# A change to a kernel

A Trainium2 kernel in raw Bass for eight cores. Each change is traced through the code before it is run; then its result is given, and at the end why.

## The inputs

From the reference program:

~~~python
kernel_name = 'mk_macaron_d1_jaxref_1024_852b52'
def setup_inputs(seed: int = 0):
    np.random.seed(seed)
    _w = jnp.asarray
    def _L0_attn_setup():
        import jax, jax.numpy as jnp
        import numpy as np
        N_HEAD = 16
        LATENT = 32
        def _rotate_half(x):
            xe = x[..., ::2]
            xo = x[..., 1::2]
            return jnp.stack((-xo, xe), axis=-1).reshape(x.shape)
        def _rope_tables(T, latent_dim, dtype):
            inv_freq = 1.0 / 10000.0 ** (jnp.arange(0, latent_dim, 2, dtype=jnp.float32) / latent_dim)
            t = jnp.arange(T, dtype=jnp.float32)
            freqs = jnp.outer(t, inv_freq)
            cos = jnp.repeat(jnp.cos(freqs), 2, axis=-1)[:, :latent_dim]
            sin = jnp.repeat(jnp.sin(freqs), 2, axis=-1)[:, :latent_dim]
            return (cos.astype(dtype), sin.astype(dtype))
        key = jax.random.key(seed)
        ks = jax.random.split(key, 14)
        C = 1024
        hd = C // N_HEAD
        L = LATENT
        s = 0.02
        return {'x': jax.random.normal(ks[0], (4, 2048, C), jnp.float32), 'c_attn_w': jax.random.normal(ks[1], (3 * C, C), jnp.float32) * s, 'c_attn_b': jnp.zeros((3 * C,), jnp.float32), 'q2l_w': jax.random.normal(ks[2], (L, hd), jnp.float32) * s, 'q2l_b': jnp.zeros((L,), jnp.float32), 'kv2l_w': jax.random.normal(ks[3], (L, hd), jnp.float32) * s, 'kv2l_b': jnp.zeros((L,), jnp.float32), 'l2o_w': jax.random.normal(ks[4], (hd, L), jnp.float32) * s, 'l2o_b': jnp.zeros((hd,), jnp.float32), 'wqk_w': jax.random.normal(ks[5], (L, L), jnp.float32) * s, 'wqk_b': jnp.zeros((L,), jnp.float32), 'cproj_w': jax.random.normal(ks[6], (C, C), jnp.float32) * s, 'cproj_b': jnp.zeros((C,), jnp.float32)}
    _L0_attn_in = _L0_attn_setup()
    def _L0_ffn_setup():
        import jax, jax.numpy as jnp
        import numpy as np
        R = 64
        key = jax.random.key(seed)
        k1, k2, k3 = jax.random.split(key, 3)
        B, S, D_IN, D_OUT = (8, 4096, 1024, 1024)
        x = jax.random.normal(k1, (B, S, D_IN), dtype=jnp.float32)
        weight = jax.random.normal(k2, (D_OUT, D_IN), dtype=jnp.float32) * (1.0 / np.sqrt(D_IN))
        disha = jax.random.normal(k3, (R, D_OUT), dtype=jnp.float32) * 0.01
        return {'x': x, 'weight': weight, 'disha': disha}
    _L0_ffn_in = _L0_ffn_setup()
    _d = {
        "L0_attn_x": _L0_attn_in["x"],
        "L0_attn_c_attn_w": _L0_attn_in["c_attn_w"],
        "L0_attn_c_attn_b": _L0_attn_in["c_attn_b"],
        "L0_attn_q2l_w": _L0_attn_in["q2l_w"],
        "L0_attn_q2l_b": _L0_attn_in["q2l_b"],
        "L0_attn_kv2l_w": _L0_attn_in["kv2l_w"],
        "L0_attn_kv2l_b": _L0_attn_in["kv2l_b"],
        "L0_attn_l2o_w": _L0_attn_in["l2o_w"],
        "L0_attn_l2o_b": _L0_attn_in["l2o_b"],
        "L0_attn_wqk_w": _L0_attn_in["wqk_w"],
        "L0_attn_wqk_b": _L0_attn_in["wqk_b"],
        "L0_attn_cproj_w": _L0_attn_in["cproj_w"],
        "L0_attn_cproj_b": _L0_attn_in["cproj_b"],
        "L0_ffn_weight": _L0_ffn_in["weight"],
        "L0_ffn_disha": _L0_ffn_in["disha"],
    }
    _x0 = _d["L0_attn_x"]
    _d["L0_attn_x"] = jax.random.normal(jax.random.fold_in(jax.random.key(seed), 1), (32, 2048, 1024), dtype=_x0.dtype)
    del _x0
    return _d
~~~

## The kernel

This version passes the check below. Parts that the changes do not touch are left out, as marked.

~~~python
import math
import numpy as np
import ml_dtypes
import contextlib
import concourse.bass as bass
import concourse.mybir as mybir
from concourse.bass_utils import run_bass_kernel_spmd
F32 = mybir.dt.float32
BF16 = mybir.dt.bfloat16
AF = mybir.ActivationFunctionType
ALU = mybir.AluOpType
AX = mybir.AxisListType
BF = ml_dtypes.bfloat16
N_CORES = 8
D = 1024
LAT = 32
T = 512
NXA = 6
NXC = 6
NX = NXA + NXC
NKV = 5
ISQL = 1.0 / math.sqrt(LAT)
EPS = 1e-5
class Counts:
    def __init__(self, known=None):
        self.known = known
        self.total = {}
        self.marks = {}
        self.seen = {}
        self.sems = {}
    def up(self, sem, key, by=1):
        self.total[sem] = self.total.get(sem, 0) + by
        self.marks[sem, key] = self.total[sem]
        return self.sems[sem], by
    def at(self, sem, key):
        return 1 if self.known is None else self.known.marks[sem, key]
    def wait_ge(self, eng, who, sem, key):
        v = self.at(sem, key)
        if self.known is not None and self.seen.get((who, sem), 0) < v:
            self.seen[who, sem] = v
            eng.wait_ge(self.sems[sem], v)
def _host_consts(seq):
    a = np.arange(0, LAT, 2, dtype=np.float32) / np.float32(LAT)
    inv = (np.float32(1.0) / (np.float32(10000.0) ** a)).astype(np.float32)
    t = np.arange(seq, dtype=np.float32)
    freqs = np.outer(t, inv).astype(np.float32)
    cos = np.repeat(np.cos(freqs), 2, axis=1)[:, :LAT]
    sin = np.repeat(np.sin(freqs), 2, axis=1)[:, :LAT]
    sgn = np.where(np.arange(LAT) % 2 == 0, 1.0, -1.0).astype(np.float32)
    cos4 = np.ascontiguousarray(np.tile(cos.T, (4, 1)))
    sin4 = np.ascontiguousarray(np.tile((sin * sgn[None, :]).T, (4, 1)))
    causal = (np.arange(128)[:, None] <= np.arange(128)[None, :]).astype(np.float32)
    ident = np.eye(128, dtype=np.float32)
    swap = ident[np.arange(128) ^ 1]
    headsum = np.zeros((128, 32), np.float32)
    for r in range(4):
        headsum[32 * r:32 * r + 32, r] = 1.0
    pick = np.zeros((128, 128), np.float32)
    pick[0] = 1.0
    pick[32] = 1.0
    consts = np.concatenate([causal, ident, swap, np.ones((128, 128), np.float32), pick, headsum], axis=1)
    return dict(cos4=cos4.astype(BF), sin4=sin4.astype(BF), consts=consts.astype(BF))
SEMS = (["pe_done", "dve_done", "act_done", "pool_done", "const_in", "small_in", "disha_in",
         "cpb_in", "rope_in", "xt_in"]
        + ["me_in%d" % i for i in range(8)]
        + ["xin%d" % i for i in range(NX)] + ["out%d" % i for i in range(NX)])
def build_program(bpc, seq):
    counted = Counts()
    _lay_down(bpc, seq, counted)
    final = Counts(counted)
    return _lay_down(bpc, seq, final)
def _ahead(n):
    o = [("st1", 0), ("st1", 1), ("F1", 0, 0), ("F1", 0, 1), ("st2", 0), ("F1", 1, 0), ("F1", 1, 1),
         ("ap2", 0), ("st1", 2), ("st2", 1), ("F1", 2, 0), ("T2", 0), ("F1", 2, 1), ("ap2", 1), ("st1", 3),
         ("st2", 2), ("F1", 3, 0), ("T2", 1), ("F1", 3, 1), ("ap2", 2), ("st2", 3)]
    if n == 0:
        o += [("T2", 2), ("ap2", 3), ("T2", 3)]
        for m in range(8):
            o += [("fold", m), ("QK", m)] + ([("R", m - 1)] if m > 0 else [])
            o += [("NQ",)] if m == 5 else []
        o += [("fold", 8), ("R", 7), ("fold", 9), ("NK",), ("fold", 10), ("MB",), ("fold", 11)]
        o += [("V", j) for j in range(4)] + [("fold", f) for f in range(12, 16)] + [("ceff",)]
    else:
        o += [("V", 0), ("T2", 2), ("ap2", 3), ("V", 1), ("T2", 3)]
        o += [("QK", 0), ("QK", 1), ("R", 0), ("QK", 2), ("R", 1), ("QK", 3), ("R", 2), ("QK", 4), ("R", 3),
              ("QK", 5), ("R", 4), ("NQ",), ("QK", 6), ("R", 5), ("QK", 7), ("R", 6), ("V", 2), ("R", 7), ("V", 3),
              ("NK",), ("MB",)]
    return [(k[0], n) + k[1:] for k in o]
def _behind(n):
    o = [("CP", 0, 0), ("CP", 0, 1), ("st3", 0), ("CP", 1, 0), ("CP", 1, 1), ("ap3", 0), ("st3", 1),
         ("CP", 2, 0), ("T3", 0), ("CP", 2, 1), ("ap3", 1), ("st3", 2), ("F2", 0, 0), ("T3", 1), ("F2", 0, 1),
         ("CP", 3, 0), ("CP", 3, 1), ("ap3", 2), ("st3", 3), ("F2", 1, 0), ("T3", 2), ("F2", 1, 1), ("ap3", 3),
         ("F2", 2, 0), ("T3", 3), ("F2", 2, 1), ("F2", 3, 0), ("F2", 3, 1)]
    return [(k[0], n) + k[1:] for k in o]
COST = {"F1": 8, "QK": 8, "V": 8, "F2": 8, "CP": 5, "R": 3, "T2": 4, "T3": 4, "NQ": 1, "NK": 1}
PARTS = {"F1": 4, "QK": 4, "V": 4, "F2": 4, "CP": 2}
def _split(o):
    out = []
    for k in o:
        n = PARTS.get(k[0], 1)
        out += [("part", k, p, n) for p in range(n - 1)] + [k]
    return out
def _share(k):
    u = k[1] if k[0] == "part" else k
    return COST.get(u[0], 0) / PARTS.get(u[0], 1)
def _cost(o):
    return sum(_share(k) for k in o)
def _weave(a, c):
    ta, tc = max(sum(COST.get(k[0], 0) for k in a), 1), max(sum(COST.get(k[0], 0) for k in c), 1)
    o, da, dc = [], 0, 0
    a, c = list(a), list(c)
    while a or c:
        if a and (not c or da / ta <= dc / tc):
            k = a.pop(0)
            da += COST.get(k[0], 0)
        else:
            k = c.pop(0)
            dc += COST.get(k[0], 0)
        o.append(k)
    return o
def _behind_of(s, nt, ns):
    if s == ns:
        return [ns - 1]
    if nt < 3:
        return [s - 1] if s >= 1 else []
    t = s % nt
    late = [] if t == 0 else [s - 2, s - 1] if t == nt - 1 else [s - 2]
    return [n for n in late if n >= 0]
def _plan(s, bpc, seq):
    nt = seq // T
    ns = bpc * nt
    behind = [k for n in (_behind_of(s, nt, ns) if s >= 0 else []) for k in _behind(n)]
    fill = _split(_weave(_ahead(s + 1) if s + 1 < ns else [], behind))
    if not 0 <= s < ns:
        return fill
    t = s % nt
    n = 4 * t + 4
    wide = [0.85 + 1.71 * (1 - max(0, c - 4 * t) / 4) for c in range(n)] * 4
    total, span = _cost(fill), sum(wide)
    o = [("S", s, 0)]
    done, i, past = 0, 0, 0
    def take(upto, most):
        nonlocal done, i
        first = done
        while i < len(fill) and done - first < most and done + _share(fill[i]) / 2 <= upto:
            done += _share(fill[i])
            o.append(fill[i])
            i += 1
    take(6, 6)
    for c in range(4 * n):
        past += wide[c] / (0.98 if behind else 0.94)
        if c + 1 < 4 * n:
            o.append(("S", s, c + 1))
        if c % n >= 4 * t or c % n == 0:
            take(total * past / span, 4)
        o.append(("PV", s, c))
        if c % n == n - 1:
            o.append(("end", s, c // n))
        if c + 1 < 4 * n:
            take(total * past / span, 999)
        if c % n == 0 and c > 0:
            o.append(("ymul", s, c // n - 1))
    o += fill[i:]
    o.append(("ymul", s, 3))
    return o
def _lay_down(bpc, seq, K):
    NT = seq // T
    NS = bpc * NT
    NSUB = 4 * NS
    nc = bass.Bass("TRN2", target_bir_lowering=False)
    def dram(name, shape, dt=F32, kind="ExternalInput"):
        return nc.dram_tensor(name, shape, dt, kind=kind).ap()
    d_x = dram("x", [bpc, seq, D])
    d_xT = dram("xT", [bpc, D, seq])
    d_out = dram("out", [bpc, seq, D], kind="ExternalOutput")
    d_wattn = dram("w_attn", [3 * D, D])
    d_cpT = dram("cprojT", [D, D])
    d_cpb = dram("cproj_b", [1, D])
    d_ffnT = dram("ffnT", [D, D])
    d_disha2 = dram("disha2", [128, D])
    NSM = 256 + 192 + 256 + 48 + 8
    d_smalls = dram("smalls", [128, NSM])
    d_bias3 = dram("bias3", [128, 3])
    d_cos4 = dram("cos4", [128, seq], BF16)
    d_sin4 = dram("sin4", [128, seq], BF16)
    d_consts = dram("consts", [128, 672], BF16)
    st = contextlib.ExitStack()
    def sb(name, shape, dt):
        return st.enter_context(nc.sbuf_tensor(name, shape, dt))
    x1_d = dram("x1_d", [NSUB, 128, D], kind="Internal")
    me_w = sb("me_w", [128, 8 * 1024], BF16)
    wqk_w = sb("wqk_w", [128, 8 * 1024], BF16)
    wv_w = sb("wv_w", [128, 8 * 512], BF16)
    cp_w = sb("cp_w", [128, 4 * 1024], BF16)
    c_eff = sb("c_eff", [64, 1024], BF16)
    x_sb = sb("x_sb", [128, NX * 1024], F32)
    xT_sb = sb("xT_sb", [128, 8 * T], BF16)
    ln_sb = sb("ln_sb", [128, 2 * 1024], BF16)
    lnT2 = sb("lnT2", [128, 8 * T], BF16)
    lnT3 = sb("lnT3", [128, 2 * 1024], BF16)
    u_sb = sb("u_sb", [128, 2 * T], BF16)
    w_sb = sb("w_sb", [128, 2 * T], BF16)
    sq_sb = sb("sq_sb", [128, 4 * T], BF16)
    q_sb = sb("q_sb", [128, 2 * 4 * T], BF16)
    k_sb = sb("k_sb", [128, NKV * 4 * T], BF16)
    v_sb = sb("v_sb", [128, NKV * 4 * T], BF16)
    PT = sb("PT", [128, 2 * 4 * T], BF16)
# ... lines 208 to 232 left out
    PS = st.enter_context(nc.psum_tensor("PS", [128, 4096], F32))
    PSB = PS.bitcast(BF16)
    causal, ident, swap = consts[:, 0:128], consts[:, 128:256], consts[:, 256:384]
    ones, pick, headsum = consts[:, 384:512], consts[:, 512:640], consts[:, 640:672]
    ROPE = ((smalls[:, 0:128], smalls[:, 128:256]), (ident, swap))
# ... lines 238 to 251 left out
    def bank(i, hi=512):
        return PS[:, 512 * i:512 * i + hi]
    def xa(i, lo=0, hi=1024):
        s = i % NXA
        return x_sb[:, 1024 * s + lo:1024 * s + hi]
    def xc(i, lo=0, hi=1024):
        s = NXA + i % NXC
        return x_sb[:, 1024 * s + lo:1024 * s + hi]
    for s in SEMS:
        K.sems[s] = st.enter_context(nc.semaphore(s))
    plan = [k for s in range(-1, NS + 1) for k in _plan(s, bpc, seq)]
    CHUNKS = [(k[1], k[2]) for k in plan if k[0] == "PV"]
    chunk_no = {k: i for i, k in enumerate(CHUNKS)}
    APPLY = [k for k in plan if k[0] in ("ap2", "ap3")]
    apply_no = {k: i for i, k in enumerate(APPLY)}
    def nchunk(n):
        return 4 * (n % NT) + 4
    step_of = {k: s for s in range(-1, NS + 1) for k in _plan(s, bpc, seq)}
    def copier(what, n):
        s = step_of[what, n, 0]
        return ("act", "act_done") if s < 0 or s >= NS or s % NT < 2 else ("dve", "dve_done")
    def emptied(k):
        if k[0] in ("T2", "T3"):
            return copier(k[0], k[1])[1], ("ev",) + k
        return "act_done" if k[0] == "R" else "dve_done", ("ev",) + k
    UNITS = [k for k in plan if k[0] in ("F1", "T2", "CP", "T3", "QK", "R", "NQ", "NK", "MB", "V", "F2")]
    unit_no = {k: i for i, k in enumerate(UNITS)}
    def dense(k):
        return 6 + unit_no[k] % 2
    SLAB = [4 + k % 8 for k in range(24)] + [6 + k % 6 for k in range(8)]
    def slab_use(k):
        for b in range(k - 1, -1, -1):
            if SLAB[b] == SLAB[k]:
                return b
        return None
    def caster(k):
        return ("dve", "dve_done") if k % 2 == 0 else ("act", "act_done")
    def sync_prog(sy):
        def part(i):
            n, j = divmod(i, 4)
            b, t = divmod(n, NT)
            return b, slice(T * t + 128 * j, T * t + 128 * j + 128)
        def load_x(i):
            b, rows = part(i)
            sy.dma_start(out=xa(i), in_=d_x[b, rows, :]).then_inc(*K.up("xin%d" % (i % NXA), i, 16))
        def load_rope(n):
            t = n % NT
            for dst, src in ((cos_sb, d_cos4), (sin_sb, d_sin4)):
                sy.dma_start(out=dst[:], in_=src[:, T * t:T * t + T]).then_inc(*K.up("rope_in", n, 16))
        def slab(k):
            before = slab_use(k)
            if before is not None:
                K.wait_ge(sy, "sync", caster(before)[1], ("cast", before))
            else:
                K.wait_ge(sy, "sync", "dve_done", ("me", min(7, SLAB[k] - 3)))
            src = d_wattn[128 * k:128 * k + 128, :] if k < 24 else d_cpT[128 * (k - 24):128 * (k - 24) + 128, :]
            sy.dma_start(out=x_sb[:, 1024 * SLAB[k]:1024 * SLAB[k] + 1024], in_=src).then_inc(
                *K.up("xin%d" % SLAB[k], ("slab", k), 16))
# ... lines 310 to 331 left out
        def keep_x1(i):
            K.wait_ge(sy, "sync", "dve_done", ("ev", "F1", i // 4, i % 4, 1))
            sy.dma_start(out=x1_d[i], in_=xa(i)).then_inc(*K.up("out%d" % (i % NXA), i, 16))
        def next_x(i):
            if i + NXA < NSUB:
                K.wait_ge(sy, "sync", "out%d" % (i % NXA), i)
                K.wait_ge(sy, "sync", "dve_done", ("ap2", i // 4, i % 4))
                load_x(i + NXA)
        def load_x1(i):
            s = NXA + i % NXC
            if i >= NXC:
                K.wait_ge(sy, "sync", "out%d" % s, i - NXC)
            else:
                K.wait_ge(sy, "sync", caster(last[s])[1], ("cast", last[s]))
            K.wait_ge(sy, "sync", "out%d" % (i % NXA), i)
            sy.dma_start(out=xc(i), in_=x1_d[i]).then_inc(*K.up("xin%d" % s, i, 16))
        def store(i):
            b, rows = part(i)
            K.wait_ge(sy, "sync", "dve_done", ("ev", "F2", i // 4, i % 4, 1))
            sy.dma_start(out=d_out[b, rows, :], in_=xc(i)).then_inc(*K.up("out%d" % (NXA + i % NXC), i, 16))
        for k in plan:
            if k[0] == "F1" and k[3] == 1:
                keep_x1(4 * k[1] + k[2])
            elif k[0] == "ap2":
                i = 4 * k[1] + k[2]
                next_x(i)
                if i < NXC:
                    load_x1(i)
            elif k[0] == "F2" and k[3] == 1:
                i = 4 * k[1] + k[2]
                if 0 < i and i - 1 + NXC < NSUB:
                    load_x1(i - 1 + NXC)
                store(i)
            elif k[0] == "QK" and k[2] == 7 and k[1] + 1 < NS:
                K.wait_ge(sy, "sync", "dve_done", ("ev", "QK", k[1], 7))
                load_rope(k[1] + 1)
        for j in range(min(NXC, NSUB)):
            K.marks["out%d" % (NXA + j), "last"] = K.total["out%d" % (NXA + j)]
            K.wait_ge(sy, "sync", "out%d" % (NXA + j), "last")
    def pool_prog(pool):
        pool.memset(mhalf[:], -0.5).then_inc(*K.up("pool_done", "const"))
        pool.memset(phalf[:], 0.5).then_inc(*K.up("pool_done", "const"))
        def load_xT(n):
            b, t = divmod(n, NT)
            if n > 0:
                K.wait_ge(pool, "pool", "pe_done", ("F1", n - 1, 3, 1))
            for h in range(2):
                pool.dma_start(out=xT3[:, 4 * h:4 * h + 4, :],
                               in_=d_xT[b, 512 * h:512 * h + 512, T * t:T * t + T].rearrange(
                                   "(d p) t -> p d t", p=128)).then_inc(*K.up("xt_in", n, 16))
        def rstd(what, n, j):
            i = 4 * (int(what[2]) - 1) + j
            f = 4.0 if what == "st1" else 1.0
            K.wait_ge(pool, "pool", "dve_done", (what, n, j))
            pool.tensor_scalar(vv[:, i:i + 1], mv[:, 2 * i + 1:2 * i + 2], f, f * EPS, ALU.mult,
                               ALU.add).then_inc(*K.up("pool_done", ("vv", what, n, j)))
            K.wait_ge(pool, "pool", "pool_done", ("vv", what, n, j))
            pool.tensor_tensor(rs[:, i:i + 1], vv[:, i:i + 1], mhalf[:], ALU.pow).then_inc(
                *K.up("pool_done", ("rs", what, n, j)))
        def square(n, m):
            K.wait_ge(pool, "pool", "act_done", ("ev", "R", n, m))
            if m >= 4:
                K.wait_ge(pool, "pool", "pe_done", ("NQ", n))
            elif n > 0:
                K.wait_ge(pool, "pool", "pe_done", ("NK", n - 1))
            src = qk_dst(n, m)
            pool.tensor_tensor(sq_sb[:, T * (m % 4):T * (m % 4) + T], src, src, ALU.mult).then_inc(
                *K.up("pool_done", ("sq", n, m)))
        def bound(n):
            K.wait_ge(pool, "pool", "dve_done", ("ev", "MB", n))
            pool.tensor_tensor(mroot[:], mx[:], phalf[:], ALU.pow).then_inc(*K.up("pool_done", ("mroot", n)))
            K.wait_ge(pool, "pool", "pool_done", ("mroot", n))
            if n >= 2:
                K.wait_ge(pool, "pool", "act_done", ("exp", n - 2, 4 * nchunk(n - 2) - 1))
            pool.tensor_scalar(bexp[:, 4 * (n % 2):4 * (n % 2) + 4], mroot[:], -1.0, None,
                               ALU.mult).then_inc(*K.up("pool_done", ("bexp", n)))
        load_xT(0)
        for k in plan:
            if k[0] in ("st1", "st2", "st3"):
                rstd(*k)
            elif k[0] == "R":
                square(*k[1:])
            elif k[0] == "MB":
                bound(k[1])
            elif k[0] == "F1" and k[2:] == (3, 1) and k[1] + 1 < NS:
                load_xT(k[1] + 1)
    def qk_dst(n, m):
        if m < 4:
            return q_sb[:, 2048 * (n % 2) + T * m:2048 * (n % 2) + T * m + T]
        return k_sb[:, 2048 * (n % NKV) + T * (m - 4):2048 * (n % NKV) + T * (m - 4) + T]
    def pe_prog(pe):
        def share(k, p, n):
            return range(8 * p // n, 8 * (p + 1) // n), start_unit(k) if p == 0 else dense(k)
        def start_unit(k):
            u = unit_no[k]
            if u >= 2:
                K.wait_ge(pe, "pe", *emptied(UNITS[u - 2]))
            return dense(k)
        def f1(n, j, h, p=3, of=4):
            ds, bk = share(("F1", n, j, h), p, of)
            K.wait_ge(pe, "pe", "xt_in", n)
            for d in ds:
                if n == 0:
                    K.wait_ge(pe, "pe", "dve_done", ("me", d))
                mm = pe.matmul(bank(bk), xT3[:, d, 128 * j:128 * j + 128],
                               me_w[:, 1024 * d + 512 * h:1024 * d + 512 * h + 512],
                               start=(d == 0), stop=(d == 7))
            if p == of - 1:
                mm.then_inc(*K.up("pe_done", ("F1", n, j, h)))
        def turn(what, n, j):
            bk = start_unit((what, n, j))
            ap = ("ap" + what[1], n, j)
            p = apply_no[ap] % 2
            K.wait_ge(pe, "pe", "dve_done", ap)
            for d in range(8):
                mm = pe.transpose(PSB4[:, bk, d, :], ln_sb[:, 1024 * p + 128 * d:1024 * p + 128 * d + 128], ident)
            mm.then_inc(*K.up("pe_done", (what, n, j)))
        def qk(n, m, p=3, of=4):
            ds, bk = share(("QK", n, m), p, of)
            for j in range(4):
                K.wait_ge(pe, "pe", *emptied(("T2", n, j)))
            if n == 0:
                K.wait_ge(pe, "pe", "act_done", ("fold", 2 * m))
                K.wait_ge(pe, "pe", "dve_done", ("fold", 2 * m + 1))
            for d in ds:
                mm = pe.matmul(bank(bk), wqk_w[:, 1024 * d + 128 * m:1024 * d + 128 * m + 128],
                               lnT2_3[:, d, :], start=(d == 0), stop=(d == 7))
            if p == of - 1:
                mm.then_inc(*K.up("pe_done", ("QK", n, m)))
        def rope(n, m):
            bk = start_unit(("R", n, m))
            K.wait_ge(pe, "pe", "dve_done", ("ev", "QK", n, m))
            for i, src in enumerate((u_sb, w_sb)):
                mm = pe.matmul(bank(bk), ROPE[m // 4][i], src[:, T * (m % 2):T * (m % 2) + T],
                               start=(i == 0), stop=(i == 1))
            mm.then_inc(*K.up("pe_done", ("R", n, m)))
        def norms(what, n):
            bk = start_unit((what, n))
            K.wait_ge(pe, "pe", "pool_done", ("sq", n, 3 if what == "NQ" else 7))
            for g in range(4):
                mm = pe.matmul(PS[32 * g:32 * g + 32, 512 * bk:512 * bk + 512], headsum,
                               sq_sb[:, T * g:T * g + T], start=True, stop=True, tile_position=(0, 32 * g))
            mm.then_inc(*K.up("pe_done", (what, n)))
        def spread(n):
            bk = start_unit(("MB", n))
            K.wait_ge(pe, "pe", "dve_done", ("diag", n))
            pe.matmul(bank(bk, 128), ones, diag[:], start=True, stop=True).then_inc(*K.up("pe_done", ("MB", n)))
        def value(n, j, p=3, of=4):
            ds, bk = share(("V", n, j), p, of)
            K.wait_ge(pe, "pe", *emptied(("T2", n, j)))
            if n == 0:
                K.wait_ge(pe, "pe", "act_done", ("fold", 22))
                K.wait_ge(pe, "pe", "dve_done", ("fold", 23))
            for d in ds:
                mm = pe.matmul(bank(bk), lnT2_3[:, d, 128 * j:128 * j + 128], wv_w[:, 512 * d:512 * d + 512],
                               start=(d == 0), stop=(d == 7))
            if p == of - 1:
                mm.then_inc(*K.up("pe_done", ("V", n, j)))
        def project(n, j, h, p=1, of=2):
            gs, bk = ((0, 1) if p == 0 else (2, 3)), start_unit(("CP", n, j, h)) if p == 0 else dense(("CP", n, j, h))
            K.wait_ge(pe, "pe", "dve_done", ("y", n, 3))
            if p == 0:
                pe.matmul(bank(bk), pick[0:64, :], c_eff[:, 512 * h:512 * h + 512], start=True, stop=False)
            for g in gs:
                mm = pe.matmul(bank(bk), y4[:, n % 3, g, 128 * j:128 * j + 128],
                               cp_w[:, 1024 * g + 512 * h:1024 * g + 512 * h + 512], start=False, stop=(g == 3))
            if p == of - 1:
                mm.then_inc(*K.up("pe_done", ("CP", n, j, h)))
        def f2(n, j, h, p=3, of=4):
            ds, bk = share(("F2", n, j, h), p, of)
            K.wait_ge(pe, "pe", *emptied(("T3", n, j)))
            for d in ds:
                mm = pe.matmul(bank(bk), lnT3_4[:, j % 2, d, :],
                               me_w[:, 1024 * d + 512 * h:1024 * d + 512 * h + 512],
                               start=(d == 0), stop=(d == 7))
            if p == of - 1:
                mm.then_inc(*K.up("pe_done", ("F2", n, j, h)))
        def scores(n, i):
            t = n % NT
            g, c = divmod(i, nchunk(n))
            off = max(0, 128 * (c - 4 * t))
            kt = (n - t + c // 4) % NKV
            e = chunk_no[n, i]
            if i == 0:
                K.wait_ge(pe, "pe", "act_done", ("ev", "R", n, 7))
            if e > 0:
                K.wait_ge(pe, "pe", "act_done", ("exp",) + CHUNKS[e - 1])
            for r in range(4):
                mm = pe.matmul(PS[:, 512 * r + off:512 * r + 512],
                               k_sb[32 * r:32 * r + 32, 2048 * kt + T * g + 128 * (c % 4):
                                    2048 * kt + T * g + 128 * (c % 4) + 128],
                               q_sb[32 * r:32 * r + 32, 2048 * (n % 2) + T * g + off:2048 * (n % 2) + T * g + T],
                               start=True, stop=True, tile_position=(32 * r, 0))
            mm.then_inc(*K.up("pe_done", ("S", n, i)))
        def values(n, i):
            t = n % NT
            g, c = divmod(i, nchunk(n))
            off = max(0, 128 * (c - 4 * t))
            kt = (n - t + c // 4) % NKV
            e = chunk_no[n, i]
            if c >= 4 * t:
                K.wait_ge(pe, "pe", "dve_done", ("mask", n, i))
                K.wait_ge(pe, "pe", "dve_done", ("ev", "V", n, c - 4 * t))
            else:
                K.wait_ge(pe, "pe", "act_done", ("exp", n, i))
            if c == 0 and e > 0:
                b = CHUNKS[e - 1]
                K.wait_ge(pe, "pe", "act_done", ("ln", b[0], b[1] // nchunk(b[0])))
                K.wait_ge(pe, "pe", "dve_done", ("yraw", b[0], b[1] // nchunk(b[0])))
            first, last = c == 0, c == nchunk(n) - 1
            for r in range(4):
                pe.matmul(PS[32 * r:32 * r + 32, 2048 + off:2560],
                          v_sb[:, 2048 * kt + 512 * (c % 4) + 128 * g + 32 * r:
                               2048 * kt + 512 * (c % 4) + 128 * g + 32 * r + 32],
                          PT4[:, e % 2, r, off:], start=first, stop=last, tile_position=(0, 32 * r))
            for r in range(4):
                mm = pe.matmul(PS[32 * r:32 * r + 32, 2560 + off:3072], ones[:, 0:32], PT4[:, e % 2, r, off:],
                               start=first, stop=last, tile_position=(0, 32 * r))
            mm.then_inc(*K.up("pe_done", ("PV", n, i)))
        def fold(f):
            for k in (2 * f, 2 * f + 1):
                K.wait_ge(pe, "pe", caster(k)[1], ("cast", k))
                if k < 24:
                    bk = 2 + k % 2
                    if k >= 2:
                        K.wait_ge(pe, "pe", caster(k - 1)[1], ("fold", k - 2))
                    else:
                        K.wait_ge(pe, "pe", "dve_done", "biases")
                    for c in range(8):
                        mm = pe.matmul(PS[:, 512 * bk + 64 * c:512 * bk + 64 * c + 64],
                                       wb[:, 1024 * (k % 4) + 128 * c:1024 * (k % 4) + 128 * c + 128],
                                       bd_q if k < 8 else bd_kv, start=True, stop=True)
                    mm.then_inc(*K.up("pe_done", ("fold", k)))
                    continue
                g, o = divmod(k - 24, 2)
                for h in range(2):
                    src = wb[:, 1024 * (k % 4) + 512 * h:1024 * (k % 4) + 512 * h + 512]
                    bk = 2 * (g % 2) + h
                    if o == 0 and g == 0:
                        K.wait_ge(pe, "pe", "dve_done", ("me", 7))
                    elif o == 0 and g == 1:
                        K.wait_ge(pe, "pe", "dve_done", ("fold", 23))
                        K.wait_ge(pe, "pe", "act_done", ("fold", 22))
                    elif o == 0:
                        K.wait_ge(pe, "pe", "dve_done", ("cpfold", g - 2, h))
                    pe.matmul(PS[64 * o:64 * o + 64, 512 * bk:512 * bk + 512], bd_l2o, src,
                              start=True, stop=True, tile_position=(0, 64 * o))
                    mm = pe.matmul(PS[0:1, 512 * (4 + h):512 * (4 + h) + 512], l2ob8[:, k - 24:k - 23], src,
                                   start=(k == 24), stop=False)
                mm.then_inc(*K.up("pe_done", ("fold", k)))
        def const_row():
            for g in range(4):
                for h in range(2):
                    K.wait_ge(pe, "pe", "dve_done", ("cpfold", g, h))
                    mm = pe.matmul(PS[0:1, 512 * (4 + h):512 * (4 + h) + 512], bv4[:, g:g + 1],
                                   cp_w[:, 1024 * g + 512 * h:1024 * g + 512 * h + 512],
                                   start=False, stop=(g == 3))
            mm.then_inc(*K.up("pe_done", "ceff"))
        DENSE = {"F1": f1, "QK": qk, "V": value, "F2": f2, "CP": project}
# ... lines 591 to 601 left out
        for k in plan:
            if k[0] == "S":
                scores(*k[1:])
            elif k[0] == "PV":
                values(*k[1:])
            elif k[0] == "part":
                DENSE[k[1][0]](*k[1][1:], k[2], k[3])
            elif k[0] == "F1":
                f1(*k[1:])
            elif k[0] in ("T2", "T3"):
                turn(*k)
            elif k[0] == "QK":
                qk(*k[1:])
            elif k[0] == "R":
                rope(*k[1:])
            elif k[0] in ("NQ", "NK"):
                norms(*k)
            elif k[0] == "MB":
                spread(k[1])
            elif k[0] == "V":
                value(*k[1:])
            elif k[0] == "CP":
                project(*k[1:])
            elif k[0] == "F2":
                f2(*k[1:])
            elif k[0] == "fold":
# ... lines 628 to 630 left out
    def turn_copy(eng, who, what, n, j):
        bk = dense((what, n, j))
        K.wait_ge(eng, who, "pe_done", (what, n, j))
        if what == "T2":
            if n > 0:
                K.wait_ge(eng, who, "pe_done", ("QK", n - 1, 7))
                K.wait_ge(eng, who, "pe_done", ("V", n - 1, 3))
            dst = lnT2_3[:, :, 128 * j:128 * j + 128]
        else:
            if j >= 2:
                K.wait_ge(eng, who, "pe_done", ("F2", n, j - 2, 1))
            elif n > 0:
                K.wait_ge(eng, who, "pe_done", ("F2", n - 1, j + 2, 1))
            dst = lnT3_4[:, j % 2, :, :]
        if who == "act":
            eng.activation(dst, PSB4[:, bk, :, :], AF.Copy).then_inc(*K.up("act_done", ("ev", what, n, j)))
        else:
            eng.tensor_copy(dst, PSB4[:, bk, :, :]).then_inc(*K.up("dve_done", ("ev", what, n, j)))
    def fold_dst(k):
        if k < 16:
            return wqk3[:, :, 64 * k:64 * k + 64]
        return wv3[:, :, 64 * (k - 16):64 * (k - 16) + 64]
    def fold_src(k):
        return PS3[:, 2 + k % 2, :].rearrange("p (d w) -> p d w", d=8)
    def cast_free(eng, who, k):
        K.wait_ge(eng, who, "xin%d" % SLAB[k], ("slab", k))
        if k >= 4:
            K.wait_ge(eng, who, "pe_done", ("fold", k - 4))
    def dve_prog(dve):
        def stats(what, n, j):
            i = 4 * n + j
            col = 4 * (int(what[2]) - 1) + j
            p = stats.count % 2
            x = xc if what == "st3" else xa
            if what == "st1":
                K.wait_ge(dve, "dve", "xin%d" % (i % NXA), i)
                if i > 0:
                    K.wait_ge(dve, "dve", "dve_done", stats.last)
            else:
                K.wait_ge(dve, "dve", "dve_done", ("ev", "F1" if what == "st2" else "CP", n, j, 1))
            for h in range(2):
                dve.bn_stats(bn6[:, 12 * p + 6 * h:12 * p + 6 * h + 6], x(i, 512 * h, 512 * h + 512)).then_inc(
# ... lines 673 to 679 left out
        def apply(what, n, j):
            i = 4 * n + j
            col = 4 * (int(what[2]) - 1) + j
            a = apply_no[what, n, j]
            K.wait_ge(dve, "dve", "pool_done", ("rs", "st" + what[2], n, j))
            if a >= 2:
                b = APPLY[a - 2]
                K.wait_ge(dve, "dve", "pe_done", ("T" + b[0][2], b[1], b[2]))
            dve.tensor_scalar(ln_sb[:, 1024 * (a % 2):1024 * (a % 2) + 1024], (xc if what == "ap3" else xa)(i), mv[:, 2 * col:2 * col + 1],
                              rs[:, col:col + 1], ALU.subtract, ALU.mult).then_inc(*K.up("dve_done", (what, n, j)))
        def f1_add(n, j, h):
            i = 4 * n + j
            k = ("F1", n, j, h)
            K.wait_ge(dve, "dve", "pe_done", k)
            K.wait_ge(dve, "dve", "pool_done", ("rs", "st1", n, j))
            x = xa(i, 512 * h, 512 * h + 512)
            dve.scalar_tensor_tensor(x, bank(dense(k)), rs[:, j:j + 1], x, ALU.mult, ALU.add).then_inc(
                *K.up("dve_done", ("ev",) + k))
        def cp_add(n, j, h):
            k = ("CP", n, j, h)
            K.wait_ge(dve, "dve", "pe_done", k)
            i = 4 * n + j
            K.wait_ge(dve, "dve", "xin%d" % (NXA + i % NXC), i)
            x = xc(i, 512 * h, 512 * h + 512)
            dve.tensor_tensor(x, bank(dense(k)), x, ALU.add).then_inc(*K.up("dve_done", ("ev",) + k))
        def f2_add(n, j, h):
            k = ("F2", n, j, h)
            K.wait_ge(dve, "dve", "pe_done", k)
            K.wait_ge(dve, "dve", "dve_done", ("ap3", n, j))
            x = xc(4 * n + j, 512 * h, 512 * h + 512)
            dve.scalar_tensor_tensor(x, bank(dense(k)), 0.5, x, ALU.mult, ALU.add).then_inc(
                *K.up("dve_done", ("ev",) + k))
        def rotate(n, m):
            k = ("QK", n, m)
            p = T * (m % 2)
            K.wait_ge(dve, "dve", "pe_done", k)
            K.wait_ge(dve, "dve", "rope_in", n)
            if m >= 2:
                K.wait_ge(dve, "dve", "pe_done", ("R", n, m - 2))
            elif n > 0:
                K.wait_ge(dve, "dve", "pe_done", ("R", n - 1, m + 6))
            for dst, tab in ((u_sb, cos_sb), (w_sb, sin_sb)):
                dve.scalar_tensor_tensor(dst[:, p:p + T], bank(dense(k)), bqk[:, m:m + 1], tab[:],
                                         ALU.add, ALU.mult).then_inc(*K.up("dve_done", ("ev",) + k))
        def norm_max(what, n):
            k = (what, n)
            K.wait_ge(dve, "dve", "pe_done", k)
            if n > 0:
                K.wait_ge(dve, "dve", "dve_done", ("diag", n - 1))
            dve.reduce_max((nq if what == "NQ" else nk)[:], bank(dense(k)), axis=AX.X).then_inc(
                *K.up("dve_done", ("ev",) + k))
            if what == "NK":
                K.wait_ge(dve, "dve", "dve_done", ("ev",) + k)
                if n % NT == 0:
                    dve.tensor_scalar(kmax[:], nk[:], 1e-15, None, ALU.max).then_inc(*K.up("dve_done", ("kmax", n)))
                else:
                    dve.tensor_tensor(kmax[:], kmax[:], nk[:], ALU.max).then_inc(*K.up("dve_done", ("kmax", n)))
                K.wait_ge(dve, "dve", "dve_done", ("kmax", n))
                dve.scalar_tensor_tensor(prod[:], nq[:], 1e-15, kmax[:], ALU.max, ALU.mult).then_inc(
                    *K.up("dve_done", ("prod", n)))
                if n > 0:
                    K.wait_ge(dve, "dve", "pe_done", ("MB", n - 1))
                K.wait_ge(dve, "dve", "dve_done", ("prod", n))
                dve.tensor_scalar(diag[:], ident, prod[:, 0:1], None, ALU.mult).then_inc(
                    *K.up("dve_done", ("diag", n)))
        def head_max(n):
            k = ("MB", n)
            K.wait_ge(dve, "dve", "pe_done", k)
            if n > 0:
                K.wait_ge(dve, "dve", "pool_done", ("mroot", n - 1))
            src = bank(dense(k), 128).rearrange("p (g w) -> p g w", g=4)[:, :, 0:4]
            dve.reduce_max(mx[:], src, axis=AX.X).then_inc(*K.up("dve_done", ("ev",) + k))
        def value_copy(n, j):
            k = ("V", n, j)
            K.wait_ge(dve, "dve", "pe_done", k)
            if n >= 2:
                K.wait_ge(dve, "dve", "pe_done", ("PV", n - 2, 4 * nchunk(n - 2) - 1))
            dst = v_sb[:, 2048 * (n % NKV) + 512 * j:2048 * (n % NKV) + 512 * j + 512]
            dve.tensor_copy(dst, bank(dense(k))).then_inc(*K.up("dve_done", ("ev",) + k))
        def mask(n, i):
            c = i % nchunk(n) - 4 * (n % NT)
            if c >= 0:
                e = chunk_no[n, i]
                sq = PT4[:, e % 2, :, 128 * c:128 * c + 128]
                K.wait_ge(dve, "dve", "act_done", ("exp", n, i))
                dve.tensor_tensor(sq, sq, causal.unsqueeze(1).to_broadcast([128, 4, 128]), ALU.mult).then_inc(
                    *K.up("dve_done", ("mask", n, i)))
        def y_copy(n, g):
            K.wait_ge(dve, "dve", "pe_done", ("PV", n, (g + 1) * nchunk(n) - 1))
            if n > 0 or g > 0:
                K.wait_ge(dve, "dve", "dve_done", ("y", n, g - 1) if g else ("y", n - 1, 3))
            dve.tensor_copy(yraw[:], bank(4)).then_inc(*K.up("dve_done", ("yraw", n, g)))
        def y_scale(n, g):
            K.wait_ge(dve, "dve", "act_done", ("rinv", n, g))
            K.wait_ge(dve, "dve", "dve_done", ("yraw", n, g))
            if n >= 3:
                K.wait_ge(dve, "dve", "pe_done", ("CP", n - 3, 3, 1))
            dve.tensor_tensor(y4[:, n % 3, g, :], yraw[:], r_sb[:], ALU.mult).then_inc(
                *K.up("dve_done", ("y", n, g)))
        def cast(k):
            cast_free(dve, "dve", k)
            dve.tensor_copy(wb[:, 1024 * (k % 4):1024 * (k % 4) + 1024],
                            x_sb[:, 1024 * SLAB[k]:1024 * SLAB[k] + 1024]).then_inc(*K.up("dve_done", ("cast", k)))
# ... lines 783 to 790 left out
                dve.tensor_copy(fold_dst(k), fold_src(k)).then_inc(*K.up("dve_done", ("fold", k)))
# ... lines 792 to 805 left out
                dve.tensor_copy(hi, row[0:1, :]).then_inc(*K.up("dve_done", ("chi", h)))
# ... lines 807 to 812 left out
            m = x_sb[:, 1024 * (3 + c):1024 * (4 + c)]
            dve.tensor_tensor(m, m, x_sb[:, 11 * 1024:12 * 1024], ALU.add).then_inc(*K.up("dve_done", ("mesum", c)))
        K.wait_ge(dve, "dve", "small_in", 0)
        dve.tensor_copy(smalls[:, 0:512], yraw[:]).then_inc(*K.up("dve_done", "smalls"))
        dve.tensor_copy(smalls[:, 512:NSM], r_sb[:, 0:NSM - 512]).then_inc(*K.up("dve_done", "smalls"))
        dve.tensor_scalar(wqkb[:], bias3[:, 2:3], ISQL, None, ALU.mult).then_inc(*K.up("dve_done", "wqkb"))
        dve.memset(c_eff[:], 0.0).then_inc(*K.up("dve_done", "czero"))
        K.wait_ge(dve, "dve", "pe_done", "biases")
        for r in range(4):
            row = slice(32 * r, 32 * r + 32)
            dve.tensor_scalar(bqk[row, 0:4], PS[row, 1024 + r:1024 + 16:4], bias3[row, 0:1], None,
                              ALU.add).then_inc(*K.up("dve_done", "biases"))
            dve.tensor_scalar(bqk[row, 4:8], PS[row, 1536 + 16 + r:1536 + 32:4], bias3[row, 1:2], None,
                              ALU.add).then_inc(*K.up("dve_done", "biases"))
            dve.tensor_scalar(bv4[row, :], PS[row, 1536 + 32 + r:1536 + 48:4], bias3[row, 1:2], None,
                              ALU.add).then_inc(*K.up("dve_done", "biases"))
        K.wait_ge(dve, "dve", "pe_done", "mesum")
        for c in range(8):
            m = x_sb[:, 1024 * (3 + c):1024 * (4 + c)]
            K.wait_ge(dve, "dve", "act_done", ("mecast", c))
            dve.scalar_tensor_tensor(me_w[:, 1024 * c:1024 * c + 1024], PS[:, 0:1024], -1.0 / D, m,
                                     ALU.mult, ALU.add).then_inc(*K.up("dve_done", ("me", c)))
        for k in plan:
            if k[0] in ("st1", "st2", "st3"):
                stats(*k)
            elif k[0] in ("ap2", "ap3"):
                apply(*k)
            elif k[0] == "F1":
                f1_add(*k[1:])
            elif k[0] in ("T2", "T3"):
                if copier(*k[0:2])[0] == "dve":
                    turn_copy(dve, "dve", *k)
            elif k[0] == "QK":
                rotate(*k[1:])
            elif k[0] in ("NQ", "NK"):
                norm_max(*k)
            elif k[0] == "MB":
                head_max(k[1])
            elif k[0] == "V":
                value_copy(*k[1:])
            elif k[0] == "CP":
                cp_add(*k[1:])
            elif k[0] == "F2":
                f2_add(*k[1:])
            elif k[0] == "S" and k[2] > 0:
                mask(k[1], k[2] - 1)
            elif k[0] == "PV" and k[2] == 4 * nchunk(k[1]) - 1:
                mask(*k[1:])
            elif k[0] == "end":
                y_copy(*k[1:])
            elif k[0] == "ymul":
                y_scale(*k[1:])
            elif k[0] == "fold":
                fold(k[2])
            elif k[0] == "ceff":
                const_row()
    def act_prog(act):
        def probs(n, i):
            t = n % NT
            g, c = divmod(i, nchunk(n))
            off = max(0, 128 * (c - 4 * t))
            e = chunk_no[n, i]
            K.wait_ge(act, "act", "pe_done", ("S", n, i))
            if i == 0:
                K.wait_ge(act, "act", "pool_done", ("bexp", n))
            if e >= 2:
                K.wait_ge(act, "act", "pe_done", ("PV",) + CHUNKS[e - 2])
            b = 4 * (n % 2) + g
            act.activation(PT4[:, e % 2, :, off:], PS3[:, 0:4, off:], AF.Exp, bias=bexp[:, b:b + 1]).then_inc(
                *K.up("act_done", ("exp", n, i)))
        def inverse(n, g):
            K.wait_ge(act, "act", "pe_done", ("PV", n, (g + 1) * nchunk(n) - 1))
            K.wait_ge(act, "act", "dve_done", ("y", n, g - 1) if g else ("y", n - 1, 3))
            act.activation(r_sb[:], bank(5), AF.Ln).then_inc(*K.up("act_done", ("ln", n, g)))
            K.wait_ge(act, "act", "act_done", ("ln", n, g))
            act.activation(r_sb[:], r_sb[:], AF.Exp, scale=-1.0).then_inc(*K.up("act_done", ("rinv", n, g)))
        def keep(n, m):
            k = ("R", n, m)
            K.wait_ge(act, "act", "pe_done", k)
            if n >= 2:
                K.wait_ge(act, "act", "pe_done", ("S", n - 2, 4 * nchunk(n - 2) - 1))
            if m < 4:
                act.activation(qk_dst(n, m), bank(dense(k)), AF.Identity, bias=wqkb[:, 0:1], scale=ISQL).then_inc(
                    *K.up("act_done", ("ev",) + k))
            else:
                act.activation(qk_dst(n, m), bank(dense(k)), AF.Copy).then_inc(*K.up("act_done", ("ev",) + k))
        def cast(k):
            cast_free(act, "act", k)
            act.activation(wb[:, 1024 * (k % 4):1024 * (k % 4) + 1024],
                           x_sb[:, 1024 * SLAB[k]:1024 * SLAB[k] + 1024], AF.Copy).then_inc(
                *K.up("act_done", ("cast", k)))
        def fold(f):
            if f == 0:
                cast(1)
            if f < 15:
                cast(2 * f + 3)
            if f < 12:
                k = 2 * f
                K.wait_ge(act, "act", "pe_done", ("fold", k))
                act.activation(fold_dst(k), fold_src(k), AF.Copy).then_inc(*K.up("act_done", ("fold", k)))
# ... lines 913 to 916 left out
        for k in plan:
            if k[0] == "S":
                probs(*k[1:])
            elif k[0] == "R":
                keep(*k[1:])
            elif k[0] in ("T2", "T3"):
                if copier(*k[0:2])[0] == "act":
                    turn_copy(act, "act", *k)
# ... lines 925 to 936 left out
def _prep_shared(inputs, seq):
    f = lambda k: np.asarray(inputs["L0_" + k], dtype=np.float32)
    q2l, kv2l, l2o, wqk = f("attn_q2l_w"), f("attn_kv2l_w"), f("attn_l2o_w"), f("attn_wqk_w")
    def blocks(m, k):
        out = np.zeros((m.shape[0] * k, m.shape[1] * k), np.float32)
        for i in range(k):
            out[m.shape[0] * i:m.shape[0] * (i + 1), m.shape[1] * i:m.shape[1] * (i + 1)] = m
        return out
    def rows(m):
        out = np.zeros((128, m.shape[1]), np.float32)
        out[0:m.shape[0]] = m
        return out
    wq = blocks(np.ascontiguousarray(wqk.T), 4)
    smalls = np.concatenate([
        wq, wq[np.arange(128) ^ 1], blocks(q2l.T, 2), blocks(kv2l.T, 2), blocks(l2o, 2),
        rows(np.tile(q2l.T, (1, 4))), rows(np.tile(kv2l.T, (1, 4))),
        rows(f("attn_c_attn_b").reshape(48, 64).T),
        np.tile(f("attn_l2o_b"), 16).reshape(8, 128).T], axis=1)
    bias3 = np.stack([np.tile(f("attn_q2l_b"), 4), np.tile(f("attn_kv2l_b"), 4),
                      np.tile(f("attn_wqk_b"), 4)], axis=1)
# ... lines 957 to 967 left out
def run(inputs, bpc, seq, n_cores):
# ... lines 969 to 973 left out
    for c in range(n_cores):
        m = dict(sh)
        m["x"] = np.ascontiguousarray(x[bpc * c:bpc * (c + 1)])
        m["xT"] = np.ascontiguousarray(x[bpc * c:bpc * (c + 1)].transpose(0, 2, 1))
        in_maps.append(m)
    res = run_bass_kernel_spmd(nc, in_maps, core_ids=list(range(n_cores)))
    return np.concatenate([np.asarray(r["out"]) for r in res.results], axis=0)
def kernel(**inputs):
    return run(inputs, bpc=4, seq=2048, n_cores=8)
~~~

## The check

Each version is built for the chip and then run in the instruction-level simulator with its race detector on. The run must end, and the outputs must be finite and agree with the reference within bounds. A version can fail by a data race, a semaphore race, a deadlock, NaN or inf, wrong values, a read of memory that it has not written, or a refusal by the build. The simulator fills memory that was never written with NaN and refuses most reads of bytes that still belong to an earlier tile.

## Change 1, to the kernel above

~~~diff
--- before.py
+++ after.py
@@ -69,9 +69,9 @@
     _lay_down(bpc, seq, counted)
     final = Counts(counted)
     return _lay_down(bpc, seq, final)
-def _ahead(n):
-    o = [("st1", 0), ("st1", 1), ("F1", 0, 0), ("F1", 0, 1), ("st2", 0), ("F1", 1, 0), ("F1", 1, 1),
-         ("ap2", 0), ("st1", 2), ("st2", 1), ("F1", 2, 0), ("T2", 0), ("F1", 2, 1), ("ap2", 1), ("st1", 3),
+def _ahead(n, ns):
+    o = [("F1", 0, 0), ("F1", 0, 1), ("st2", 0), ("F1", 1, 0), ("F1", 1, 1),
+         ("ap2", 0), ("st2", 1), ("F1", 2, 0), ("T2", 0), ("F1", 2, 1), ("ap2", 1),
          ("st2", 2), ("F1", 3, 0), ("T2", 1), ("F1", 3, 1), ("ap2", 2), ("st2", 3)]
     if n == 0:
         o += [("T2", 2), ("ap2", 3), ("T2", 3)]
@@ -85,14 +85,22 @@
         o += [("QK", 0), ("QK", 1), ("R", 0), ("QK", 2), ("R", 1), ("QK", 3), ("R", 2), ("QK", 4), ("R", 3),
               ("QK", 5), ("R", 4), ("NQ",), ("QK", 6), ("R", 5), ("QK", 7), ("R", 6), ("V", 2), ("R", 7), ("V", 3),
               ("NK",), ("MB",)]
-    return [(k[0], n) + k[1:] for k in o]
+    o = [(k[0], n) + k[1:] for k in o]
+    if n == 0:
+        o = [("st1", 0, j) for j in range(4)] + o
+    for j, before in enumerate([("QK", n, 2), ("QK", n, 5), ("QK", n, 7), ("V", n, 3)]):
+        if n + 1 < ns:
+            o.insert(o.index(before), ("st1", n + 1, j))
+    return o
 def _behind(n):
     o = [("CP", 0, 0), ("CP", 0, 1), ("st3", 0), ("CP", 1, 0), ("CP", 1, 1), ("ap3", 0), ("st3", 1),
          ("CP", 2, 0), ("T3", 0), ("CP", 2, 1), ("ap3", 1), ("st3", 2), ("F2", 0, 0), ("T3", 1), ("F2", 0, 1),
          ("CP", 3, 0), ("CP", 3, 1), ("ap3", 2), ("st3", 3), ("F2", 1, 0), ("T3", 2), ("F2", 1, 1), ("ap3", 3),
          ("F2", 2, 0), ("T3", 3), ("F2", 2, 1), ("F2", 3, 0), ("F2", 3, 1)]
     return [(k[0], n) + k[1:] for k in o]
-COST = {"F1": 8, "QK": 8, "V": 8, "F2": 8, "CP": 5, "R": 3, "T2": 4, "T3": 4, "NQ": 1, "NK": 1}
+TENSOR = {"F1": 8, "QK": 8, "V": 8, "F2": 8, "CP": 5, "R": 3, "T2": 4, "T3": 4, "NQ": 1, "NK": 1}
+VECTOR = {"st1": 6, "st2": 6, "st3": 6, "ap2": 3, "ap3": 3, "F1": 3, "QK": 6, "V": 3, "CP": 3, "F2": 3,
+          "NQ": 3, "NK": 4, "MB": 2}
 PARTS = {"F1": 4, "QK": 4, "V": 4, "F2": 4, "CP": 2}
 def _split(o):
     out = []
@@ -100,22 +108,24 @@
         n = PARTS.get(k[0], 1)
         out += [("part", k, p, n) for p in range(n - 1)] + [k]
     return out
-def _share(k):
+def _tensor(k):
     u = k[1] if k[0] == "part" else k
-    return COST.get(u[0], 0) / PARTS.get(u[0], 1)
-def _cost(o):
-    return sum(_share(k) for k in o)
+    return TENSOR.get(u[0], 0) / PARTS.get(u[0], 1)
+def _vector(k):
+    return VECTOR.get(k[0], 0)
+def _cost(k):
+    return _tensor(k) + 0.5 * _vector(k)
 def _weave(a, c):
-    ta, tc = max(sum(COST.get(k[0], 0) for k in a), 1), max(sum(COST.get(k[0], 0) for k in c), 1)
+    ta, tc = max(sum(map(_cost, a)), 1), max(sum(map(_cost, c)), 1)
     o, da, dc = [], 0, 0
     a, c = list(a), list(c)
     while a or c:
         if a and (not c or da / ta <= dc / tc):
             k = a.pop(0)
-            da += COST.get(k[0], 0)
+            da += _cost(k)
         else:
             k = c.pop(0)
-            dc += COST.get(k[0], 0)
+            dc += _cost(k)
         o.append(k)
     return o
 def _behind_of(s, nt, ns):
@@ -130,34 +140,43 @@
     nt = seq // T
     ns = bpc * nt
     behind = [k for n in (_behind_of(s, nt, ns) if s >= 0 else []) for k in _behind(n)]
-    fill = _split(_weave(_ahead(s + 1) if s + 1 < ns else [], behind))
+    fill = _weave(_split(_ahead(s + 1, ns)) if s + 1 < ns else [], _split(behind))
     if not 0 <= s < ns:
         return fill
     t = s % nt
     n = 4 * t + 4
     wide = [0.85 + 1.71 * (1 - max(0, c - 4 * t) / 4) for c in range(n)] * 4
-    total, span = _cost(fill), sum(wide)
+    total, span = sum(map(_cost, fill)), sum(wide)
+    pace = 0.98 if behind else 0.94
     o = [("S", s, 0)]
     done, i, past = 0, 0, 0
-    def take(upto, most):
+    def take(upto, tensor=999, vector=999):
         nonlocal done, i
-        first = done
-        while i < len(fill) and done - first < most and done + _share(fill[i]) / 2 <= upto:
-            done += _share(fill[i])
+        while i < len(fill) and done + _cost(fill[i]) / 2 <= upto and tensor > 0 and vector > 0:
+            done += _cost(fill[i])
+            tensor -= _tensor(fill[i])
+            vector -= _vector(fill[i])
             o.append(fill[i])
             i += 1
-    take(6, 6)
+    take(9, tensor=6)
     for c in range(4 * n):
-        past += wide[c] / (0.98 if behind else 0.94)
+        past += wide[c]
+        upto = total * past / (span * pace)
         if c + 1 < 4 * n:
             o.append(("S", s, c + 1))
         if c % n >= 4 * t or c % n == 0:
-            take(total * past / span, 4)
+            take(upto, tensor=4)
+        if c == 4 * n - 1:
+            o.append(("mask", s, c))
         o.append(("PV", s, c))
         if c % n == n - 1:
             o.append(("end", s, c // n))
         if c + 1 < 4 * n:
-            take(total * past / span, 999)
+            take(upto, vector=2)
+            o.append(("mask", s, c + 1))
+            take(upto)
+        if c == 0:
+            o.insert(o.index(("S", s, 1)) + 1, ("mask", s, 0))
         if c % n == 0 and c > 0:
             o.append(("ymul", s, c // n - 1))
     o += fill[i:]
@@ -538,6 +557,8 @@
                 b = CHUNKS[e - 1]
                 K.wait_ge(pe, "pe", "act_done", ("ln", b[0], b[1] // nchunk(b[0])))
                 K.wait_ge(pe, "pe", "dve_done", ("yraw", b[0], b[1] // nchunk(b[0])))
+            if e == 0:
+                K.wait_ge(pe, "pe", "dve_done", ("y", -1, 3))
             first, last = c == 0, c == nchunk(n) - 1
             for r in range(4):
                 pe.matmul(PS[32 * r:32 * r + 32, 2048 + off:2560],
@@ -854,9 +875,7 @@
                 cp_add(*k[1:])
             elif k[0] == "F2":
                 f2_add(*k[1:])
-            elif k[0] == "S" and k[2] > 0:
-                mask(k[1], k[2] - 1)
-            elif k[0] == "PV" and k[2] == 4 * nchunk(k[1]) - 1:
+            elif k[0] == "mask":
                 mask(*k[1:])
             elif k[0] == "end":
                 y_copy(*k[1:])
~~~

### Trace

1. The hunks in order.
 - `_ahead(n, ns)`: drops `st1` from its own list, prepends four for n = 0, and inserts `("st1", n + 1, j)` before QK 2, QK 5, QK 7 and V 3. Touches x_sb slots, bn6, mv, rs, and the `xin*` waits on the DVE queue.
 - `COST` becomes `TENSOR` and `VECTOR`; `_share` becomes `_tensor`, `_vector`, `_cost`; `_weave` weighs with `_cost`. Order only.
 - `_plan`: splits before weaving, paces by the new cost, and emits explicit `("mask", s, c)` entries. Touches PT.
 - `values`: for e == 0, PE waits on `dve_done` at `("y", -1, 3)`. Touches PSUM banks 4 and 5.
 - `dve_prog`: masks are dispatched by the `mask` entries instead of by `S` and `PV`.

2. Names. `_ahead` is called with `ns` in `_plan`, and no printed line still uses `COST` or `_share`. The key `("y", -1, 3)` must already exist, since `inverse(0, 0)` waits on it in the original; its marking line is left out. The `o.index(("S", s, 1))` insert is reached after `("S", s, 1)` is appended at c = 0, because 4n is at least 16.

3. Statistics columns. Is `rs[:, j]` overwritten by st1 of tile n+1 while `f1_add(n, j, h)` still needs it? All F1 entries of n precede QK 2 of n in the list. DVE therefore issues `f1_add` first, and Pool's `rstd` waits for `dve_done` of the later st1. ScalarE/VectorE queues are strict FIFO as the Trainium skill states, and the counter is reached only after that later instruction. The overwrite is ordered.

4. Steady state of the moved st1. For n = 3, j = 2: i = 4·4 + 2 = 18, slot 18 % 6 = 0. Its load is `next_x(12)`, issued at `("ap2", 3, 0)` after `out0` of tile 12. That ap2 lies before QK 2 of n = 3, so DVE has issued it before it meets st1. For j = 3 the load follows `("ap2", 3, 1)`; for j = 0 and 1 it follows ap2 2 and 3 of n = 2. No cycle arises there.

5. First trip, n = 0. The list runs `fold 0, QK 0, fold 1, QK 1, R 0, fold 2, st1(1,0), QK 2, R 1, fold 3, QK 3, R 2, fold 4, ...`. The new entry makes DVE execute `K.wait_ge(dve, "dve", "xin%d" % (i % NXA), i)` with i = 4, so it waits on `xin4` for x tile 4. Slot 4 is `x_sb[:, 4096:5120]`. Who else writes that slot at this time?

6. `SLAB = [4 + k % 8 for k in range(24)] + ...` puts weight slabs 0, 8 and 16 in column block 4, the same bytes as `xa(4)`, on the same semaphore `xin4`. Slabs 24 to 31 go to 6..11, so slab 16 is the last user of slot 4. `slab(16)` waits for the cast of slab 8, and x tile 4 can only stay in the slot once `cast(16)` has read slab 16. The lines that issue the initial x loads are left out. An earlier load of tile 4 would be overwritten by slab 16 before st1 and F1 of tile 4 in the original, where st1(1,0) came after every fold; so the load that satisfies the passing kernel follows cast 16. This rests on printed slot arithmetic, not on the hidden line.

7. Can cast 16 happen before DVE reaches st1(1,0)? `caster(16)` is DVE, since 16 is even. `cast_free` also demands `pe_done` of `("fold", 12)`, which PE executes in fold unit 6. DVE's own stream would have to place cast 16 before st1(1,0), that is, no later than its fold 2.

8. Where does PE stop? With DVE held at st1(1,0), `rotate(0, 2)` behind it is not issued. PE goes on through QK 2, R 1, fold 3 and QK 3 as far as their waits let it; then `rope(0, 2)` has `K.wait_ge(pe, "pe", "dve_done", ("ev", "QK", 0, 2))`. That increment belongs to the blocked `rotate(0, 2)`. Fold 4, fold 5 and fold 6 lie behind R 2 in PE's stream, so `("fold", 12)` is never issued.

9. The loop closes whichever place the left-out DVE `fold` gives cast 16. DVE waits for `xin4` of tile 4; Sync may load it only after cast 16; cast 16 needs PE's fold 12; PE is held at R 2 for DVE's rotation of QK 2; that rotation is behind the DVE wait. No Sync or ACT action breaks this: ACT casts only odd slabs, and Sync's `slab(16)` by itself does not satisfy a wait counted up to the later tile-4 load.

10. Could `xin4` reach the value early through other increments? `Counts.up` records the running total in Sync order, so the mark for tile 4 includes every slab in slot 4 plus the tile's own 16. Slab loads alone fall short of it.

11. Remaining place: masks. At c = 4n − 2 the loop appends `("mask", s, 4n − 1)` after the PV, and at c = 4n − 1 the `if c == 4 * n - 1` line appends the same entry again. The last chunk is masked twice. The factor is 0 or 1, so the value is unchanged. But the second read-modify-write of `sq` waits only on `("exp", n, i)`, not on the first mask's `dve_done`; the Trainium skill on VectorE says a same-engine read after write is not made safe by the drain. That is a possible race in step s = 0, well after the startup step −1.

12. The PE wait at e == 0: the first PV is in step 0, after `ceff` in step −1, so DVE's producer precedes it. It adds no cycle of its own.

13. Weighing. The duplicated mask is a possible race, but execution must first complete step −1. The cycle through st1(1,0), slot 4, cast 16, fold 12 and R 2 lies in step −1 and holds on every schedule. The forecast is that the engines stop there and the run does not end.

Verdict before the run: it deadlocks (chance of passing: 4 in 100).

### Result

The version deadlocked.

~~~text
DeadlockException: Deadlock detected!
simulate(): machine quiescent with 5 timeline(s) still parked — deadlock:
  Core 0: DVE waits for SP, SP waits for DVE.
  Core 0: DVE is stuck at I-878 (EventSemaphore, just before kernel.py:693): xin4 (Sem122) is 32 and must be >= 64. SP I-98 (DMACopy, kernel.py:327) would add 16, but comes 1 instruction after I-97, where SP is stuck; 10 more instructions would add to it.
  Core 0: SP is stuck at I-97 (EventSemaphore, just before kernel.py:327): dve_done (Sem101) is 79 and must be >= 85. DVE I-880 (BNStats, kernel.py:693) would add 1, but comes 2 instructions after I-878, where DVE is stuck; 1974 more instructions would add to it.
  Core 0: PL is stuck at I-22056 (EventSemaphore, just before kernel.py:405): dve_done (Sem101) is 79 and must be >= 82. DVE I-880 (BNStats, kernel.py:693) would add 1, but comes 2 instructions after I-878, where DVE is stuck; 1974 more instructions would add to it.
  Core 0: PE is stuck at I-4898 (EventSemaphore, just before kernel.py:476): dve_done (Sem101) is 79 and must be >= 84. DVE I-880 (BNStats, kernel.py:693) would add 1, but comes 2 instructions after I-878, where DVE is stuck; 1974 more instructions would add to it.
  Core 0: ACT is stuck at I-20006 (EventSemaphore, just before kernel.py:914): pe_done (Sem100) is 27 and must be >= 29. PE I-4908 (Matmult, kernel.py:476) would add 1, but comes 10 instructions after I-4898, where PE is stuck; 2167 more instructions would add to it.
~~~

## Trying a fix

Step 9's cycle: DVE at st1(1,0) has `xin4` 32, slabs 0 and 8, and needs 64, slab 16 plus tile 4. SP needs `dve_done` 85, has 79. Tile-1 statistics must follow the startup folds. Step 11's duplicate mask goes; `_weave` must keep a unit's parts together.

~~~diff
--- before.py
+++ after.py
@@ -90,6 +90,8 @@
         o = [("st1", 0, j) for j in range(4)] + o
     for j, before in enumerate([("QK", n, 2), ("QK", n, 5), ("QK", n, 7), ("V", n, 3)]):
-        if n + 1 < ns:
+        if 0 < n < ns - 1:
             o.insert(o.index(before), ("st1", n + 1, j))
+    if n == 0 and ns > 1:
+        o += [("st1", 1, j) for j in range(4)]
     return o
 def _behind(n):
@@ -118,8 +120,10 @@
 def _weave(a, c):
     ta, tc = max(sum(map(_cost, a)), 1), max(sum(map(_cost, c)), 1)
-    o, da, dc = [], 0, 0
+    o, da, dc, first = [], 0, 0, True
     a, c = list(a), list(c)
     while a or c:
-        if a and (not c or da / ta <= dc / tc):
+        if not (o and o[-1][0] == "part"):
+            first = bool(a) and (not c or da / ta <= dc / tc)
+        if first:
             k = a.pop(0)
             da += _cost(k)
@@ -167,6 +171,4 @@
         if c % n >= 4 * t or c % n == 0:
             take(upto, tensor=4)
-        if c == 4 * n - 1:
-            o.append(("mask", s, c))
         o.append(("PV", s, c))
         if c % n == n - 1:
~~~

After `ceff`, DVE has cast every slab, so tiles 4 to 7 can arrive. Unpatched weaving would let V 1 and T2 3 finish inside F2(0, 1) by the printed costs; its first part would then wait on a later unit of its own bank. Whole units remove that second deadlock, and each chunk keeps one mask. The risk left is the new interleaving of `ap2` and `ap3` around two `ln_sb` halves, and left-out lines; the printed gaps look sufficient. Chance of passing: 82 in 100.

The patched version passed the check.

The run confirms that the three mends pass together, not each alone; the patched version was not run on a chip. The cycle is cured, but the early start of tile 1's statistics and part-level weaving are given up. "Tile-1 statistics must follow the startup folds" is stricter than the cycle demands: the `xin4` wait need only follow the DVE work that the loads up to its count depend on. "DVE has cast every slab" is false: `caster` gives odd slabs to ACT. That tiles 4 and 5 can arrive also rests on left-out loads. The weaving deadlock was computed, not run.

## Why change 1 failed

The deciding rule is the code's: each queue runs its waits in order, so a wait must not stand before work that its own load needs. Before the change, the statistics of tile 1 came in step 0, after all the folds, which kept the `xin4` wait behind the casts. A chip would hang too: the Trainium skill on debugging hangs names unsatisfiable semaphore waits as a cause.

The trace in hindsight. Steps 5 and 6 decided it: the early `xin4` wait and slot 4's slabs. The outcome was reached through a longer loop than the reported one.

Step 8, "then `rope(0, 2)`", is false. PE stops earlier, at QK 3's `start_unit`, where `UNITS[u - 2]` is QK 2. Step 9, "PE is held at R 2", is false likewise, and step 13 repeats it by naming R 2 in the cycle. SP already waits for cast 8, which stands behind DVE's own wait, so no PE step is needed to close the loop.

Step 11's duplicated mask is real in the code; its race was not run, and the patched version lacks it. "Remaining place: masks" overlooks another place: splitting before weaving lets the parts of two units interleave, while `UNITS` numbers a unit by its last part and `start_unit` waits by that number. That was not run on its own either, and the patched version keeps the parts of a unit together. Steps 2 and 12 rested on the left-out producer of `("y", -1, 3)`.

To carry over. When a wait moves earlier in an in-order engine's list, list every load on that semaphore up to the awaited count and check that none needs, directly or through another queue, work queued behind the wait on the same engine.
